# Finer-grained interleaving of score matmuls with the other steps in the static schedule of a fused cross-attention and MoE kernel

A Trainium2 kernel in raw Bass, reviewed for correctness before it was run.

## The reference

~~~python
import numpy as np
import jax
import jax.numpy as jnp
def _softmax(x, axis=-1):
    return jax.nn.softmax(x, axis=axis)
def _gelu(x):
    return jax.nn.gelu(x, approximate=True)
def _silu(x):
    return jax.nn.silu(x)
def _sigmoid(x):
    return jax.nn.sigmoid(x)
def _layernorm(x, axis=-1, eps=1e-05):
    m = jnp.mean(x, axis=axis, keepdims=True)
    v = jnp.var(x, axis=axis, keepdims=True)
    return (x - m) / jnp.sqrt(v + eps)
def _scatter_add(tgt, idx, src, axis=0):
    return tgt.at[idx].add(src)
def _segment_sum(src, seg, n):
    return jax.ops.segment_sum(src, seg, n)
kernel_name = 'mk_xattn_ffn_d1_seqx_r8_5d8995'
def setup_inputs(seed: int=0):
    np.random.seed(seed)
    _w = jnp.asarray
    def _rec_inputs():
        import jax
        import jax.numpy as jnp
        _rk = jax.random.key(seed)
        x = -0.0005207 + 1.001 * jax.random.normal(jax.random.fold_in(_rk, 1), (64, 64, 128), jnp.float32)
        _lenS = 64 - jax.random.randint(jax.random.fold_in(_rk, 7), (64,), 0, max(1, 64 // 4) + 1, jnp.int32)
        _lenS2 = 64 - jax.random.randint(jax.random.fold_in(_rk, 8), (64,), 0, max(1, 64 // 4) + 1, jnp.int32)
        _ctx_1024P = jax.random.normal(jax.random.fold_in(_rk, 11), (64, 16, 128), jnp.float32)
        _ctx_1024c = jax.random.dirichlet(jax.random.fold_in(_rk, 511), 0.3 * jnp.ones((16,), jnp.float32), (64, 64))
        _ctx_1024t = jnp.einsum('bsk,bkd->bsd', _ctx_1024c, _ctx_1024P)
        _ctx_1024t = _ctx_1024t * jax.lax.rsqrt(jnp.mean(jnp.square(_ctx_1024t)) + 1e-12) * 0.953939
        ctx_1024 = -0.000514642 + 1.00011 * (_ctx_1024t + 0.3 * jax.random.normal(jax.random.fold_in(_rk, 611), (64, 64, 128), jnp.float32))
        _validS = jnp.arange(64)[None, :] < _lenS[:, None]
        _validS2 = jnp.arange(64)[None, :] < _lenS2[:, None]
        _causal = jnp.tril(jnp.ones((64, 64), dtype=bool))
        mask_1xSxS2_bf1 = jnp.ones((1, 64, 64), dtype=bool)
        return (x, ctx_1024, mask_1xSxS2_bf1)
    x, ctx_1024, mask_1xSxS2_bf1 = _rec_inputs()
    def _L0_xattn_setup():
        import jax, jax.numpy as jnp
        import numpy as np
        import math
        H_SIZE = 128
        N_HEADS = 16
        D_K = H_SIZE // N_HEADS
        def sinusoidal_pe(d_model, max_length):
            pos = jnp.arange(max_length, dtype=jnp.float32)[:, None]
            theta = pos / 10000.0 ** (jnp.arange(0, d_model, 2, dtype=jnp.float32) / d_model)
            pe = jnp.stack([jnp.sin(theta), jnp.cos(theta)], axis=-1).reshape(max_length, d_model)
            return pe
        def left_shift(x):
            L = x.shape[-2]
            M = x.shape[-1] - L
            flat = x.reshape(x.shape[:-2] + (-1,))
            i = jnp.arange(L)[:, None]
            j = jnp.arange(M)[None, :]
            idx = 2 * L - 1 + i * (M + L - 1) + j
            out = flat[..., idx]
            keep = j - i <= M - L
            return jnp.where(keep, out, jnp.zeros((), dtype=x.dtype))
        key = jax.random.key(seed)
        ks = jax.random.split(key, 12)
        B, T, S = (1, 256, 256)
        s = 1.0 / math.sqrt(H_SIZE)
        inp = {'q': jax.random.normal(ks[0], (B, T, H_SIZE), jnp.float32), 'k': jax.random.normal(ks[1], (B, S, H_SIZE), jnp.float32), 'v': jax.random.normal(ks[2], (B, S, H_SIZE), jnp.float32), 'mask': jnp.ones((B, T, S), dtype=bool), 'w_q': jax.random.normal(ks[3], (H_SIZE, H_SIZE), jnp.float32) * s, 'w_k': jax.random.normal(ks[4], (H_SIZE, H_SIZE), jnp.float32) * s, 'w_v': jax.random.normal(ks[5], (H_SIZE, H_SIZE), jnp.float32) * s, 'w_p': jax.random.normal(ks[6], (H_SIZE, H_SIZE), jnp.float32) * s, 'w_o': jax.random.normal(ks[7], (H_SIZE, H_SIZE), jnp.float32) * s, 'b_u': jax.random.uniform(ks[8], (N_HEADS, D_K), jnp.float32, -s, s), 'b_v': jax.random.uniform(ks[9], (N_HEADS, D_K), jnp.float32, -s, s)}
        return inp
    _L0_xattn_all = _L0_xattn_setup()
    _L0_xattn_in = {k: v for k, v in _L0_xattn_all.items() if k in ('w_q', 'w_k', 'w_v', 'w_p', 'w_o', 'b_u', 'b_v')}
    del _L0_xattn_all
    def _L0_ffn_setup():
        import jax, jax.numpy as jnp
        import numpy as np
        H = 128
        I = 128
        E = 8
        key = jax.random.key(seed)
        ks = jax.random.split(key, 8)
        s = 0.02
        x = jax.random.normal(ks[0], (4, 256, H), dtype=jnp.float32)
        Wg = jax.random.normal(ks[1], (H, E), dtype=jnp.float32) * s
        bg = jnp.zeros((E,), dtype=jnp.float32)
        W1 = jax.random.normal(ks[2], (E, H, I), dtype=jnp.float32) * s
        b1 = jnp.zeros((E, I), dtype=jnp.float32)
        W2 = jax.random.normal(ks[3], (E, I, H), dtype=jnp.float32) * s
        b2 = jnp.zeros((E, H), dtype=jnp.float32)
        return {'x': x, 'Wg': Wg, 'bg': bg, 'W1': W1, 'b1': b1, 'W2': W2, 'b2': b2}
    _L0_ffn_all = _L0_ffn_setup()
    _L0_ffn_in = {k: v for k, v in _L0_ffn_all.items() if k in ('Wg', 'bg', 'W1', 'b1', 'W2', 'b2')}
    del _L0_ffn_all
    return {'x': x, 'ctx_1024': ctx_1024, 'mask_1xSxS2_bf1': mask_1xSxS2_bf1, 'L0_xattn_w_q': _L0_xattn_in['w_q'], 'L0_xattn_w_k': _L0_xattn_in['w_k'], 'L0_xattn_w_v': _L0_xattn_in['w_v'], 'L0_xattn_w_p': _L0_xattn_in['w_p'], 'L0_xattn_w_o': _L0_xattn_in['w_o'], 'L0_xattn_b_u': _L0_xattn_in['b_u'], 'L0_xattn_b_v': _L0_xattn_in['b_v'], 'L0_ffn_Wg': _L0_ffn_in['Wg'], 'L0_ffn_bg': _L0_ffn_in['bg'], 'L0_ffn_W1': _L0_ffn_in['W1'], 'L0_ffn_b1': _L0_ffn_in['b1'], 'L0_ffn_W2': _L0_ffn_in['W2'], 'L0_ffn_b2': _L0_ffn_in['b2']}
def reference(x, ctx_1024, mask_1xSxS2_bf1, L0_xattn_w_q, L0_xattn_w_k, L0_xattn_w_v, L0_xattn_w_p, L0_xattn_w_o, L0_xattn_b_u, L0_xattn_b_v, L0_ffn_Wg, L0_ffn_bg, L0_ffn_W1, L0_ffn_b1, L0_ffn_W2, L0_ffn_b2):
    import jax
    import jax.numpy as jnp
    def _L0_xattn_ref(q, k, v, mask, w_q, w_k, w_v, w_p, w_o, b_u, b_v):
        import jax, jax.numpy as jnp
        import numpy as np
        import math
        H_SIZE = 128
        N_HEADS = 16
        D_K = H_SIZE // N_HEADS
        def sinusoidal_pe(d_model, max_length):
            pos = jnp.arange(max_length, dtype=jnp.float32)[:, None]
            theta = pos / 10000.0 ** (jnp.arange(0, d_model, 2, dtype=jnp.float32) / d_model)
            pe = jnp.stack([jnp.sin(theta), jnp.cos(theta)], axis=-1).reshape(max_length, d_model)
            return pe
        def left_shift(x):
            L = x.shape[-2]
            M = x.shape[-1] - L
            flat = x.reshape(x.shape[:-2] + (-1,))
            i = jnp.arange(L)[:, None]
            j = jnp.arange(M)[None, :]
            idx = 2 * L - 1 + i * (M + L - 1) + j
            out = flat[..., idx]
            keep = j - i <= M - L
            return jnp.where(keep, out, jnp.zeros((), dtype=x.dtype))
        b, t, _ = q.shape
        s = k.shape[1]
        qh = (q @ w_q).reshape(b, t, N_HEADS, D_K).transpose(0, 2, 1, 3)
        kh = (k @ w_k).reshape(b, s, N_HEADS, D_K).transpose(0, 2, 1, 3)
        vh = (v @ w_v).reshape(b, s, N_HEADS, D_K).transpose(0, 2, 1, 3)
        pe = sinusoidal_pe(H_SIZE, 2 * s)[::-1].astype(q.dtype)
        ph = (pe @ w_p).reshape(2 * s, N_HEADS, D_K).transpose(1, 0, 2)
        ac = jnp.einsum('bhtd,bhsd->bhts', qh + b_u[None, :, None, :], kh)
        bd = jnp.einsum('bhtd,hmd->bhtm', qh + b_v[None, :, None, :], ph)
        bd = left_shift(bd)
        scores = (ac + bd) / math.sqrt(D_K)
        scores = jnp.where(mask[:, None, :, :], scores, jnp.float32(-jnp.inf))
        attn = jax.nn.softmax(scores, axis=-1)
        out = jnp.einsum('bhts,bhsd->bthd', attn, vh).reshape(b, t, H_SIZE)
        return out @ w_o
    def _L0_ffn_ref(x, Wg, bg, W1, b1, W2, b2):
        import jax, jax.numpy as jnp
        import numpy as np
        H = 128
        I = 128
        E = 8
        B, S, Hd = x.shape
        xf = x.reshape(-1, Hd)
        logits = xf @ Wg + bg
        gates = jax.nn.softmax(logits, axis=-1)
        idx = jnp.argmax(gates, axis=-1)
        h = jax.nn.gelu(jnp.einsum('th,ehi->tei', xf, W1) + b1, approximate=False)
        y = jnp.einsum('tei,eih->teh', h, W2) + b2
        out = jnp.take_along_axis(y, idx[:, None, None], axis=1)[:, 0, :]
        return out.reshape(B, S, Hd)
    x = x + _L0_xattn_ref(_layernorm(x, axis=-1), ctx_1024, ctx_1024, mask_1xSxS2_bf1, L0_xattn_w_q, L0_xattn_w_k, L0_xattn_w_v, L0_xattn_w_p, L0_xattn_w_o, L0_xattn_b_u, L0_xattn_b_v)
    x = x + _L0_ffn_ref(_layernorm(x, axis=-1), L0_ffn_Wg, L0_ffn_bg, L0_ffn_W1, L0_ffn_b1, L0_ffn_W2, L0_ffn_b2)
    return x
_drawn_inputs = setup_inputs
def setup_inputs(seed=0):
    import zlib
    import numpy as np
    out = dict(_drawn_inputs(seed))
    spreads = {'L0_ffn_bg': (0.0, 0.1), 'L0_ffn_b1': (0.0, 0.8), 'L0_ffn_b2': (0.0, 0.1)}
    factors = {'L0_xattn_b_u': 3.86, 'L0_xattn_b_v': 8.0}
    for name, (base, spread) in spreads.items():
        noise = np.random.default_rng([zlib.crc32(name.encode()), seed]).standard_normal(out[name].shape)
        drawn = base * np.exp(spread * noise) if base else spread * noise
        out[name] = jnp.asarray(drawn.astype(out[name].dtype))
    for name, factor in factors.items():
        out[name] = (out[name] * factor).astype(out[name].dtype)
    return out
~~~

## The kernel before

This version passed the check below.

Parts that the change does not touch are left out, as marked.

~~~python
from contextlib import ExitStack
import concourse.bass as bass
from concourse import mybir
F32 = mybir.dt.float32
BF16 = mybir.dt.bfloat16
U8 = mybir.dt.uint8
ALU = mybir.AluOpType
ACT = mybir.ActivationFunctionType
AX = mybir.AxisListType.X
B, T, D = 64, 64, 128
H, DK = 16, 8
HP = H // 2
E = 8
GB = 16
G = B // GB
GT = GB * T
HT = GT // 2
TT = HT // 128
NT = GT // 128
IH = 16
NM = H // 4
NQ = G * NM
NU = 2 * NQ
EPS = 1e-5
SCALE = float(DK) ** -0.5
NEG = 1e30
Q_PART = (0, 0, 0, 1, 1, 2)
K_PART = (0, 1, 2, 0, 1, 0)
NS = len(Q_PART)
RUNS_K = ((0, 3, 0, 1), (3, 2, 0, 1), (5, 1, 0, 1))
RUNS_Q = ((0, 3, 0, 0), (3, 2, 1, 0), (5, 1, 2, 0))
KC = NS * 2 * DK
KB = KC + 6
VW = DK + 1
def schedule():
    GAP = (0, None)
    def front(k):
        items = []
        for hf in range(2):
            items += [(0, ("load", k, hf)), (0, ("ln1", k, hf)), (9, ("cT", k, hf)), GAP, (9, ("xT", k, hf)),
                      (9, ("k", k, hf)), GAP, (9, ("q", k, hf)), (14, ("v", k, hf)), GAP]
        return items + [(0, ("stack", k))]
    def post(k):
        items = [(0, ("norm", k, hf)) for hf in range(2)] + [GAP]
        for hf in range(2):
            items += [(0, ("load_x1", k, hf)), (9, ("aT", k, hf)), GAP, (14, ("proj", k, hf)), (0, ("ln2", k, hf)),
                      GAP, GAP, (9, ("x2T", k, hf)), GAP, (5, ("gate", k, hf)), GAP, (5, ("ohT", k, hf)), GAP]
            items += [(3, ("sel", k, hf, e)) for e in range(3)]
            items += [(0, ("pick", k, hf, "up", e)) for e in range(2)] + [GAP]
            for e in range(E):
                if e + 3 < E:
                    items.append((3, ("sel", k, hf, e + 3)))
                if e + 2 < E:
                    items.append((0, ("pick", k, hf, "up", e + 2)))
                items.append((9, ("up", k, hf, e)))
            items.append((2, ("gelu", k, hf)))
            items += [(0, ("pick", k, hf, "down", e)) for e in range(2)] + [GAP]
            for e in range(E):
                if e + 2 < E:
                    items.append((0, ("pick", k, hf, "down", e + 2)))
                items.append((9, ("down", k, hf, e)))
            items += [(2, ("y", k, hf)), GAP, (9, ("out", k, hf))]
        return items
    def fill(out, items, share):
        cost = 0
        while items and cost < share:
            c, item = items.pop(0)
            if item is None:
                break
            out.append(item)
            cost += c
    def worth(items):
        return sum(c for c, _ in items)
    out = []
    for _, item in front(0):
        if item == ("xT", 0, 0):
            out.append(("setup", 0))
        if item == ("v", 0, 0):
            out.append(("zeros", 0))
        if item is not None:
            out.append(item)
    for g in range(G + 1):
        ahead = front(g + 1) if g + 1 < G else []
        behind = post(g - 1) if g else []
        if g == G:
            out += [("shift", NU - 1), ("pv", NQ - 1)] + [item for _, item in behind if item]
            break
        slots = 4 * NM
        for s in range(slots):
            u, half = 2 * NM * g + s // 2, s % 2
            out.append(("scores", u, half))
            if half == 0 and u % 2 and u >= 3:
                out.append(("pv", (u - 3) // 2))
            if half == 1 and u:
                out.append(("shift", u - 1))
            fill(out, ahead, worth(ahead) / max(slots * 3 // 4 - s, 1))
            if s >= 2:
                fill(out, behind, worth(behind) / (slots - s))
            if half == 1:
                out.append(("rows", u))
        out += [item for _, item in ahead + behind if item]
    return out
MISC = ("xT", "cT", "q", "k", "v", "aT", "proj", "x2T", "gate", "ohT", "sel", "out")
def xattn_moe_kernel(nc, x, ctx_in, mask, w_q, w_k, w_v, w_p, w_o, b_u, b_v, Wg, bg, W1, b1, W2, b2,
                     c_ident, c_pe, c_small, c_shift, c_perm, c_ones, out):
    steps = schedule()
    turn = {item: n for n, item in enumerate(i for i in steps if i[0] in MISC)}
    x_t = x.rearrange("(k b) t d -> k (b t) d", b=GB).rearrange("k (c n p) d -> (k c) p n d", c=2, p=128)
    c_t = ctx_in.rearrange("(k b) t d -> k (b t) d", b=GB).rearrange("k (c n p) d -> (k c) p n d", c=2, p=128)
    o_t = out.rearrange("(k b) t d -> k (b t) d", b=GB).rearrange("k (c n p) d -> (k c) p n d", c=2, p=128)
    q_dram = nc.dram_tensor("q_parts", (G, 3, D, GT), BF16, kind="Internal").ap()
    k_dram = nc.dram_tensor("k_parts", (G, 3, D, GT), BF16, kind="Internal").ap()
    p_dram = nc.dram_tensor("p_parts", (3, D, 128), BF16, kind="Internal").ap()
    c_dram = nc.dram_tensor("c_parts", (3, H, 128), BF16, kind="Internal").ap()
    ctx = ExitStack()
    with ctx:
        def sb(name, shape, dt=F32):
            return ctx.enter_context(nc.sbuf_tensor(name, shape, dt))
        def sem(name):
            return ctx.enter_context(nc.semaphore(name))
        ident = sb("ident", [128, 128])
        small = sb("small", [128, 64])
        head_of = small[:, 0:16]
        minus_lo = small[:, 16:17]
        shift_own = small[:, 17:49]
        order = small[:, 49:57]
        wq, wk, wv, wo = (sb(n, [128, 128]) for n in ("wq", "wk", "wv", "wo"))
        picked = sb("picked", [128, 4, HT])
        wq_in, wk_in, wp_in, wp = (picked[:, 0, 128 * i:128 * i + 128] for i in range(4))
        perm, pe_rev, shift_f = (picked[:, 1, 128 * i:128 * i + 128] for i in range(3))
        rev = picked[:, 2, 0:256].rearrange("p (a t) -> p a t", a=2)
        cst = picked[0:H, 3, 0:256].rearrange("p (a t) -> p a t", a=2)
        w1 = sb("w1", [128, E, 128])
        w2 = sb("w2", [128, E, 128])
        wg = sb("wg", [128, E])
# ... lines 136 to 140 left out
        mask_f = sb("mask_f", [128, 64])
        mask_neg = sb("mask_neg", [64, 2, 64], BF16)
        ident_h = sb("ident_h", [128, 128], BF16)
        shift_sel = sb("shift_sel", [128, 128], BF16)
        bias_diff = sb("bias_diff", [128, 1])
# ... lines 146 to 160 left out
        xn = sb("xn", [128, TT, D])
        xT = sb("xT", [128, HT])
        cT = sb("cT", [128, HT])
        qf = sb("qf", [128, HT])
        kf = sb("kf", [128, HT])
# ... lines 166 to 171 left out
        k_st = [sb(f"k_st{i}", [128, HP // 2, GT], BF16) for i in range(3)]
        val = [sb(f"val{i}", [128, GB, HP, 2 * VW]) for i in range(2)]
        colmax = sb("colmax", [128, 2, 32])
        rowmax = sb("rowmax", [128, 32])
        rowmax_h = sb("rowmax_h", [128, 32], BF16)
        shift_v = sb("shift_v", [128, 2, 32], BF16)
        shift_x = sb("shift_x", [128, 2, 2, 16, 32], BF16)
        prob = sb("prob", [128, 2, 2 * GB, T])
        att = sb("att", [128, NT, HP, 2 * VW])
        rden = sb("rden", [128, TT * H])
# ... lines 182 to 201 left out
        ps = ctx.enter_context(nc.psum_tensor("ps", [128, 8, 512], F32))
# ... lines 203 to 213 left out
        S = {n: sem("s_" + n) for n in names}
# ... lines 215 to 219 left out
        N_CONST = 11
# ... lines 221 to 225 left out
        def read_wait(eng, item):
            n = turn[item] if isinstance(item, tuple) else item
            eng.wait_ge(full[n % 2], n // 2 + 1)
            return misc[n % 2], free[n % 2]
        def pick(eng, done, what, c, e, n):
            eng.wait_ge(S["chosen"], E * c + e + 1)
            if what == "up":
                eng.wait_ge(S["x2T"], c + 1)
                src = x2T
            else:
                eng.wait_ge(S["hid"], c + 1)
                src = hid
            if n >= 2:
                m = n - 2
                half, kind, i = m // E, (m // (E // 2)) % 2, m % (E // 2)
                eng.wait_ge(S[("up", "down")[kind]], E * half + 2 * i + e % 2 + 1)
            eng.tensor_tensor(picked[:, 2 * (e % 2) + n % 2, :], src[:], chosen[:, e, :], ALU.mult).then_inc(done, 1)
        block = ctx.enter_context(nc.Block())
        @block.sync
        def _(sp):
# ... lines 246 to 258 left out
            for item in steps:
                what, k = item[0], item[1]
                if what == "load":
                    c = 2 * k + item[2]
                    if c:
                        sp.wait_ge(S["xn"], c * TT)
                        sp.dma_start(x_in[:], x_t[c]).then_inc(S["x_in"], 16)
                        sp.wait_ge(S["cT"], c)
                        sp.dma_start(c_in[:], c_t[c]).then_inc(S["c_in"], 16)
                    if c == 1:
# ... lines 269 to 288 left out
                elif what == "stack":
# ... lines 290 to 301 left out
                    for m in range(2):
                        n = 2 * k + m
                        if n >= 3:
                            sp.wait_ge(S["scored"], 2 * NM * (n - 2))
                        for h2 in range(2):
                            rows = slice(64 * m + 32 * h2, 64 * m + 32 * h2 + 32)
# ... lines 308 to 334 left out
        def _(pool):
            pool.memset(mhalf[:], -0.5).then_inc(S["mhalf"], 1)
            def inverse_root(c, stat, variance, scaled, root, suffix):
                pool.wait_ge(S["mv" + suffix], TT * (c + 1))
                if c:
                    pool.wait_ge(S["rstd" + suffix], c)
                    pool.wait_ge(S["xn" + suffix], TT * c)
                pool.tensor_scalar(scaled[:], variance, EPS, None, ALU.add).then_inc(S["vare" + suffix], 1)
                pool.wait_ge(S["vare" + suffix], c + 1)
                if c == 0:
# ... lines 345 to 378 left out
        def _(act):
            for item in steps:
                what, k = item[0], item[1]
                if what == "shift":
# ... lines 383 to 387 left out
                    for iq in range(2):
                        i = (2 * ih + iq) * IH
                        act.activation(prob[:, v % 2, :, i:i + IH], score[u % 2][iq].rearrange(
                            "p (hb i) -> p hb i", i=IH), ACT.Exp, scale=SCALE).then_inc(S["prob"], 1)
                    continue
                if what == "pv":
# ... lines 394 to 406 left out
                if what in ("xT", "cT"):
                    bank, done = read_wait(act, item)
                    if c:
                        act.wait_ge(S["q_done" if what == "xT" else "cT_used"], c)
                    act.activation((xT if what == "xT" else cT)[:], bank, ACT.Copy).then_inc(S[what], 1)
                    act.wait_ge(S[what], c + 1)
                    act.sem_inc(done, 1)
                elif what in ("q", "k"):
# ... lines 415 to 422 left out
                    if k and hf == 0:
                        act.wait_ge(S[what + "_out"], 16 * k)
                    act.activation(part[:, 0, cols], bank, func, **args).then_inc(S[what + "h"], 1)
                    act.wait_ge(S[what + "h"], c + 1)
                    act.sem_inc(done, 1)
                elif what == "v" :
                    bank, done = read_wait(act, item)
                    if k >= 2:
                        act.wait_ge(S["pv"], NM * (k - 1))
                    if c == 0:
                        act.wait_ge(S["val_zeroed"], 6)
# ... lines 434 to 443 left out
                elif what == "aT":
                    bank, done = read_wait(act, item)
                    if c:
                        act.wait_ge(S["proj_done"], c)
                    act.activation(aT[:], bank, ACT.Copy).then_inc(S["aT"], 1)
                    act.wait_ge(S["aT"], c + 1)
                    act.sem_inc(done, 1)
                elif what == "x2T":
                    bank, done = read_wait(act, item)
                    if c:
                        act.wait_ge(S["gated"], c)
                        act.wait_ge(S["picked_v"], E * (c - 1) + E // 2)
                        act.wait_ge(S["picked_p"], E * (c - 1) + E // 2)
                    act.activation(x2T[:], bank, ACT.Copy).then_inc(S["x2T"], 1)
                    act.wait_ge(S["x2T"], c + 1)
                    act.sem_inc(done, 1)
                elif what == "ohT":
                    bank, done = read_wait(act, item)
                    if c:
                        act.wait_ge(S["ffn_full"], 2 * c)
                    act.activation(ohT[:], bank[0:3 * E, :], ACT.Copy).then_inc(S["ohT"], 1)
                    act.wait_ge(S["ohT"], c + 1)
                    act.sem_inc(done, 1)
                elif what == "sel":
                    e = item[3]
                    bank, done = read_wait(act, item)
                    if c:
                        act.wait_ge(S["picked_p" if e % 2 else "picked_v"], E * (c - 1) + E // 2 + e // 2 + 1)
                    act.activation(chosen[:, e, :], bank, ACT.Copy).then_inc(S["chosen"], 1)
                    act.wait_ge(S["chosen"], E * c + e + 1)
# ... lines 474 to 486 left out
        def _(dve):
            dve.wait_ge(S["first_consts"], 16 * 4)
            def permute(dst, src):
                for hpar in range(2):
                    for mh in range(2):
                        o = dst[:, 64 * mh:64 * mh + 64].rearrange("k (r hpar ml) -> k hpar ml r", hpar=2, ml=2)
                        i = src[:, 64 * hpar + 32 * mh:64 * hpar + 32 * mh + 32].rearrange("k (ml r) -> k ml r", ml=2)
                        dve.tensor_copy(o[:, hpar, :, :], i).then_inc(S["w_perm"], 1)
            permute(wq, wq_in)
            permute(wk, wk_in)
            def setup():
# ... lines 498 to 500 left out
                dve.tensor_copy(b_perm[:], score[0][0][:, 0:2]).then_inc(S["b_perm"], 1)
                dve.tensor_copy(ident_h[:], ident[:]).then_inc(S["prep"], 1)
                dve.tensor_copy(shift_sel[:], shift_f).then_inc(S["prep"], 1)
                dve.tensor_copy(mask_f[:], mask_u[:]).then_inc(S["prep"], 1)
                dve.wait_ge(S["b_perm"], 1)
                dve.tensor_tensor(bias_diff[:], b_perm[:, 1:2], b_perm[:, 0:1], ALU.subtract).then_inc(S["prep"], 1)
                dve.wait_ge(S["prep"], 4)
                dve.tensor_scalar(bias_heads[:], head_of, bias_diff[:, 0:1], None, ALU.mult)\
                   .then_inc(S["bias_heads"], 1)
                for h2 in range(2):
                    dve.tensor_scalar(mask_neg[:, h2, :], mask_f[0:64, :], 1.0, NEG, ALU.subtract, ALU.mult)\
                       .then_inc(S["prep"], 1)
                dve.tensor_reduce(any_key[:, 0:1], mask_f[:], AX, ALU.max).then_inc(S["prep"], 1)
# ... lines 514 to 531 left out
                        dve.wait_ge(S["val_zeroed"], 3 * i + 1)
                        for hpar in range(2):
                            dve.memset(val[i][64 * hpar:64 * hpar + 64, :, :, hpar * VW + DK], 1.0)\
                               .then_inc(S["val_zeroed"], 1)
            def split(whole, rest, parts, done, n):
                dve.tensor_copy(parts[0], whole).then_inc(done, 1)
                dve.wait_ge(done, n + 1)
                dve.tensor_tensor(rest, whole, parts[0], ALU.subtract).then_inc(done, 1)
                dve.wait_ge(done, n + 2)
                dve.tensor_copy(parts[1], rest).then_inc(done, 1)
                dve.wait_ge(done, n + 3)
                dve.tensor_tensor(parts[2], rest, parts[1], ALU.subtract).then_inc(done, 1)
            def norm_stats(c, tiles, stat, agg, suffix):
                if c:
                    dve.wait_ge(S["xn" + suffix], TT * c)
                    dve.wait_ge(S["rstd" + suffix], c)
                for t in range(TT):
                    dve.bn_stats(stat[:, t, :], tiles(t)).then_inc(S["stats" + suffix], 1)
                for t in range(TT):
                    dve.wait_ge(S["stats" + suffix], TT * c + t + 1)
                    dve.bn_aggr(agg[:, t, :], stat[:, t, :]).then_inc(S["mv" + suffix], 1)
            def norm_apply(c, tiles, agg, root, dst, suffix):
                dve.wait_ge(S["rstd" + suffix], c + 1)
                dve.wait_ge(S["mv" + suffix], TT * (c + 1))
                for t in range(TT):
                    dve.tensor_scalar(dst[:, t, :], tiles(t), agg[:, t, 0:1], root[:, t:t + 1],
                                      ALU.subtract, ALU.mult).then_inc(S["xn" + suffix], 1)
            for item in steps:
                what, k = item[0], item[1]
                if what == "setup":
                    setup()
                    continue
                if what == "zeros":
                    zeros()
                    continue
                if what == "scores":
                    u = k
                    if u >= 2:
                        dve.wait_ge(S["rows"], u - 1)
                    for ih in (item[2],):
                        dve.wait_ge(S["scored"], 2 * u + ih + 1)
                        dve.tensor_reduce(colmax[:, u % 2, ih * 16:(ih + 1) * 16],
                                          score[u % 2][ih].rearrange("p (b i) -> p b i", i=32), AX, ALU.max,
                                          apply_transpose=True).then_inc(S["colmaxed"], 1)
                    continue
                if what == "rows":
                    u = k
                    dve.wait_ge(S["rows"], u + 1)
                    if u:
                        dve.wait_ge(S["shift_v"], u)
                    dve.tensor_reduce(rowmax[:], row_ps.rearrange("p (jh i) -> p i jh", jh=2), AX, ALU.max)\
                       .then_inc(S["rowmaxed"], 1)
                    dve.wait_ge(S["rowmaxed"], u + 1)
                    dve.tensor_copy(rowmax_h[:], rowmax[:]).then_inc(S["rowmax_h"], 1)
                    dve.wait_ge(S["rowmax_h"], u + 1)
                    if u >= 2:
                        dve.wait_ge(S["shift_x"], 2 * (u - 1))
                    dve.scalar_tensor_tensor(shift_v[:, u % 2, :], rowmax_h[:], minus_lo, rowmax[:],
                                             ALU.mult, ALU.add).then_inc(S["shift_v"], 1)
                    continue
                if len(item) < 3 or what in ("load", "load_x1"):
                    continue
                hf = item[2]
                c = 2 * k + hf
                cols = slice(hf * HT, (hf + 1) * HT)
                if what == "ln1":
                    dve.wait_ge(S["x_in"], 16 * (c + 1))
                    norm_stats(c, lambda t: x_in[:, t, :], stats, mv, "")
                    if c:
                        dve.wait_ge(S["xT_used"], c)
                    norm_apply(c, lambda t: x_in[:, t, :], mv, rstd, xn, "")
                elif what in ("q", "k"):
                    full_f, part, rest = (qf, q_part, r1q) if what == "q" else (kf, k_part, r1k)
                    dve.wait_ge(S[what + "f"], c + 1)
                    dve.wait_ge(S[what + "h"], c + 1)
                    if c:
                        dve.wait_ge(S[what + "l"], c)
                    dve.tensor_tensor(rest[:], full_f[:], part[:, 0, cols], ALU.subtract).then_inc(S["r1" + what], 1)
                    dve.wait_ge(S["r1" + what], c + 1)
                    if k and hf == 0:
                        dve.wait_ge(S[what + "_out"], 16 * k)
                    dve.tensor_copy(part[:, 1, cols], rest[:]).then_inc(S[what + "m"], 1)
                elif what == "norm":
                    dve.wait_ge(S["att"], NM * (k + 1))
                    sums = att[:, hf * TT:(hf + 1) * TT, :, :].rearrange("p n h (hpar v) -> p (n h hpar) v", hpar=2)
                    if c:
# ... lines 618 to 622 left out
                    for hpar in range(2):
                        dve.scalar_tensor_tensor(
                            att_n[:, hf, :, :].rearrange("p n (hpar h d) -> p n hpar h d", hpar=2, d=DK)[:, :, hpar, :, :],
                            att[:, hf * TT:(hf + 1) * TT, :, hpar * VW:hpar * VW + DK], any_key[:, 2:3],
                            rden[:].rearrange("p (n h hpar) -> p n h hpar", n=TT, hpar=2)[:, :, :, hpar]
                            .unsqueeze(3).broadcast_to([128, TT, HP, DK]), ALU.mult, ALU.mult)\
                           .then_inc(S["attn_n"], 1)
                elif what == "proj":
                    bank, done = read_wait(dve, item)
                    dve.wait_ge(S["x_res"], 16 * (c + 1))
# ... lines 633 to 637 left out
                    dve.sem_inc(done, 1)
                elif what == "ln2":
                    norm_stats(c, lambda t: x1[:, hf, t, :], stats2, mv2, "2")
                    if c:
                        dve.wait_ge(S["x2T"], c)
                    norm_apply(c, lambda t: x1[:, hf, t, :], mv2, rstd2, xn2, "2")
                elif what == "gate":
                    bank, done = read_wait(dve, item)
                    if c:
                        dve.wait_ge(S["onehot"], c)
                    else:
                        dve.wait_ge(S["late_consts"], 16 * 5)
                    dve.tensor_tensor(logit[:], bank[:, 0:TT * E].rearrange("p (n e) -> p n e", e=E),
                                      bg_row[:].unsqueeze(1).broadcast_to([128, TT, E]), ALU.add)\
                       .then_inc(S["logit"], 1)
                    dve.wait_ge(S["logit"], c + 1)
                    dve.sem_inc(done, 1)
                    dve.tensor_reduce(top[:], logit[:], AX, ALU.max).then_inc(S["top"], 1)
                    dve.wait_ge(S["top"], c + 1)
                    dve.tensor_tensor(is_top[:], logit[:], top[:].unsqueeze(2).broadcast_to([128, TT, E]),
                                      ALU.is_equal).then_inc(S["is_top"], 1)
                    dve.wait_ge(S["is_top"], c + 1)
                    dve.tensor_tensor(key[:], is_top[:], order.unsqueeze(1).broadcast_to([128, TT, E]),
                                      ALU.mult).then_inc(S["key"], 1)
                    dve.wait_ge(S["key"], c + 1)
                    dve.tensor_reduce(first[:], key[:], AX, ALU.max).then_inc(S["first"], 1)
                    dve.wait_ge(S["first"], c + 1)
                    if c:
                        dve.wait_ge(S["ohT"], c)
                    for s in range(3):
                        last = dve.tensor_tensor(onehot[:, :, s, :], key[:],
                                                 first[:].unsqueeze(2).broadcast_to([128, TT, E]), ALU.is_equal)
                    last.then_inc(S["onehot"], 1)
                elif what == "pick" and item[4] % 2 == 0:
                    kind, e = item[3:]
                    pick(dve, S["picked_v"], kind, c, e, (E // 2) * (2 * c + (kind == "down")) + e // 2)
                elif what == "out":
                    bank, done = read_wait(dve, item)
# ... lines 676 to 680 left out
        def _(pe):
            def setup():
                pe.wait_ge(S["consts"], 16 * N_CONST)
                pe.matmul(score[0][0][:, 0:2], perm, b_uv[:], start=True, stop=True).then_inc(S["b_ps"], 1)
                pe.wait_ge(S["w_perm"], 12)
                pe.matmul(score[0][1][:, 0:128], wp, pe_rev, start=True, stop=True).then_inc(S["ph_rev"], 1)
                pe.wait_ge(S["bias_heads"], 1)
                pe.wait_ge(S["rev"], 1)
                pe.matmul(score[1][0][0:H, 0:128], bias_heads[:], rev[:, 0, :], start=True, stop=True)\
                  .then_inc(S["ph_cst"], 1)
            def transposes(item, tiles, rows=128):
                bank, done = fill_wait(pe, item)
                for t in range(TT):
                    last = pe.transpose(bank[0:rows, t * 128:(t + 1) * 128], tiles(t), ident[:])
                return last, done
            def pv(v):
                g, m = divmod(v, NM)
                pe.wait_ge(S["prob"], 4 * (v + 1))
                pe.wait_ge(S["v_in"], 8 * (g + 1))
                pe.wait_ge(S["rowmaxed"], min(2 * v + 3, NU))
                if v:
                    pe.wait_ge(S["att"], v)
                for b in range(GB):
                    r = 64 * (b % 2)
                    for h2 in range(2):
                        at = ((b // 2) * 2 + h2) * 2 * VW
                        last = pe.matmul(pv_ps[r:r + 64, at:at + 2 * VW], prob[:, v % 2, h2 * GB + b, :],
                                         val[g % 2][:, b, 2 * m + h2, :], start=True, stop=True)
                last.then_inc(S["pv"], 1)
            for item in steps:
                what, k = item[0], item[1]
                if what == "setup":
                    setup()
                elif what == "scores":
                    u = k
                    v, ih = divmod(u, 2)
                    n, ml = divmod(v, NM // 2)
                    m = v % NM
                    if ih == 0 and ml == 0 and item[2] == 0:
                        pe.wait_ge(q_in[n % 3], 16 * 6 * (n // 3 + 1))
                        pe.wait_ge(k_in[n % 3], 16 * 6 * (n // 3 + 1))
                    if u == 0 and item[2] == 0:
                        pe.wait_ge(S["prep"], 7)
                        pe.wait_ge(S["rev"], 2)
                        pe.wait_ge(S["pos_in"], 16 * 13)
                        pe.wait_ge(S["ones"], 16 * 3)
                    if u >= 2:
                        pe.wait_ge(S["prob"], 2 * (u - 2) + item[2] + 1)
                    qs, ks = q_st[n % 3], k_st[n % 3]
                    for iq in (item[2],):
                        bank = score[u % 2][iq]
                        i0 = (2 * ih + iq) * IH
                        rows = [bank[64 * hpar:64 * hpar + 64, :].rearrange("p (h2 b i) -> p h2 b i", h2=2, b=GB)
                                for hpar in range(2)]
                        query = [qs[:, 2 * hpar + ml, :, :].rearrange("p h2 (b t) -> p h2 b t", b=GB)
                                 for hpar in range(2)]
                        for b in range(GB):
                            for hpar in range(2):
                                pe.matmul(rows[hpar][:, :, b, :], ks[0:KC, 2 * hpar + ml, b * T:(b + 1) * T],
                                          query[hpar][0:KC, :, b, i0:i0 + IH], start=(b == 0), stop=False,
                                          skip_group_check=True)
                        for i in range(IH):
                            t = T - 1 - i0 - i
                            for hpar in range(2):
                                pe.matmul(rows[hpar][:, :, :, i], pos[0:KB, 4 * (m // 2) + 2 * hpar + ml, t:t + T],
                                          query[hpar][0:KB, :, :, i0 + i], start=False, stop=False,
                                          skip_group_check=True)
                        pe.matmul(bank, mask_neg[:].rearrange("p a j -> p (a j)"),
                                  ident_h[0:64, i0:i0 + IH].unsqueeze(1).broadcast_to([64, 2 * GB, IH]),
                                  start=False, stop=True, skip_group_check=True).then_inc(S["scored"], 1)
                elif what == "rows":
                    u = k
                    pe.wait_ge(S["colmaxed"], 2 * (u + 1))
                    if u >= 3:
                        pe.wait_ge(S["att"], (u - 1) // 2)
                    for h2 in range(2):
                        r = slice(64 * h2, 64 * h2 + 64)
                        for part in range(2):
                            o = slice(64 * h2 + 32 * part, 64 * h2 + 32 * part + 32)
                            last = pe.matmul(row_ps[o, :], colmax[r, u % 2, :], ident[r, r], start=True, stop=True)
                    last.then_inc(S["rows"], 1)
                elif what == "pv":
                    pv(k)
                elif what == "shift":
                    u = k
                    pe.wait_ge(S["shift_x"], 2 * (u + 1))
                    for ih in range(2):
                        last = pe.matmul(score[u % 2][ih], shift_sel[:], shift_x[:, u % 2, ih, :, :], start=False,
                                         stop=True, skip_group_check=True)
                    last.then_inc(S["shifted"], 1)
                elif what in ("load", "load_x1", "stack", "ln1", "ln2", "norm", "zeros", "pick"):
                    pass
                else:
                    hf = item[2]
                    c = 2 * k + hf
                    if what == "xT":
                        pe.wait_ge(S["xn"], TT * (c + 1))
                        if c == 0:
                            pe.wait_ge(S["first_consts"], 16 * 4)
                        last, done = transposes(item, lambda t: xn[:, t, :])
                        last.then_inc(done, 1)
                        pe.wait_ge(done, turn[item] // 2 + 1)
                        pe.sem_inc(S["xT_used"], 1)
                    elif what == "cT":
                        pe.wait_ge(S["c_in"], 16 * (c + 1))
                        last, done = transposes(item, lambda t: c_in[:, t, :])
                        last.then_inc(done, 1)
                    elif what == "q":
                        bank, done = fill_wait(pe, item)
                        pe.wait_ge(S["xT"], c + 1)
                        if c == 0:
                            pe.wait_ge(S["w_perm"], 8)
                        pe.matmul(bank, wq[:], xT[:], start=True, stop=True).then_inc(done, 1)
                        pe.wait_ge(done, turn[item] // 2 + 1)
                        pe.sem_inc(S["q_done"], 1)
                    elif what == "k":
                        bank, done = fill_wait(pe, item)
                        pe.wait_ge(S["cT"], c + 1)
                        pe.matmul(bank, wk[:], cT[:], start=True, stop=True).then_inc(done, 1)
                    elif what == "v":
                        bank, done = fill_wait(pe, item)
                        for t in range(TT):
                            last = pe.matmul(bank[:, t * 128:(t + 1) * 128], cT[:, t * 128:(t + 1) * 128], wv[:],
                                             start=True, stop=True)
                        last.then_inc(done, 1)
                        pe.wait_ge(done, turn[item] // 2 + 1)
                        pe.sem_inc(S["cT_used"], 1)
                    elif what == "aT":
                        pe.wait_ge(S["attn_n"], 2 * (c + 1))
                        last, done = transposes(item, lambda t: att_n[:, hf, t, :])
                        last.then_inc(done, 1)
                        pe.wait_ge(done, turn[item] // 2 + 1)
                        pe.sem_inc(S["aT_used"], 1)
                    elif what == "proj":
                        bank, done = fill_wait(pe, item)
                        pe.wait_ge(S["aT"], c + 1)
                        if c == 0:
                            pe.wait_ge(S["late_consts"], 16 * 5)
                        for t in range(TT):
                            last = pe.matmul(bank[:, t * 128:(t + 1) * 128], aT[:, t * 128:(t + 1) * 128], wo[:],
                                             start=True, stop=True)
                        last.then_inc(done, 1)
                        pe.wait_ge(done, turn[item] // 2 + 1)
                        pe.sem_inc(S["proj_done"], 1)
                    elif what == "x2T":
                        pe.wait_ge(S["xn2"], TT * (c + 1))
                        last, done = transposes(item, lambda t: xn2[:, t, :])
                        last.then_inc(done, 1)
                    elif what == "gate":
                        bank, done = fill_wait(pe, item)
                        pe.wait_ge(S["x2T"], c + 1)
                        for t in range(TT):
                            last = pe.matmul(bank[:, t * E:(t + 1) * E], x2T[:, t * 128:(t + 1) * 128], wg[:],
# ... lines 834 to 841 left out
                    elif what == "sel":
                        e = item[3]
                        bank, done = fill_wait(pe, item)
                        pe.wait_ge(S["ohT"], c + 1)
                        pe.matmul(bank, ident_h[0:E, e:e + 1].broadcast_to([E, 128]), ohT[0:E, :], start=True, stop=True).then_inc(done, 1)
                    elif what in ("up", "down"):
                        e = item[3]
                        n = (E // 2) * (2 * c + (what == "down")) + e // 2
                        pe.wait_ge(S["picked_p" if e % 2 else "picked_v"], n + 1)
                        if e == 0:
                            if what == "down":
# ... lines 853 to 855 left out
                        pe.matmul(ffn_ps, (w1 if what == "up" else w2)[:, e, :], picked[:, 2 * (e % 2) + n % 2, :],
                                  start=(e == 0), stop=False).then_inc(S[what], 1)
                    elif what in ("gelu", "y"):
                        if c == 0 and what == "gelu":
# ... lines 860 to 891 left out
_INS = ["x", "ctx_1024", "mask_1xSxS2_bf1", "L0_xattn_w_q", "L0_xattn_w_k", "L0_xattn_w_v", "L0_xattn_w_p",
        "L0_xattn_w_o", "L0_xattn_b_u", "L0_xattn_b_v", "L0_ffn_Wg", "L0_ffn_bg", "L0_ffn_W1", "L0_ffn_b1",
        "L0_ffn_W2", "L0_ffn_b2"]
def kernel(**inputs):
# ... lines 896 to 901 left out
    def give(name, a):
        arrays[name] = a
        args.append(nc.dram_tensor(name, a.shape, _mybir.dt.from_np(a.dtype), kind="ExternalInput").ap())
# ... lines 905 to 909 left out
    args.append(nc.dram_tensor("out_0_dram", (B, T, D), _mybir.dt.float32, kind="ExternalOutput").ap())
# ... lines 911 to 914 left out
~~~

## The change

Each half-unit of score work, formerly one step, is cut into four parts: two of eight content matmul pairs and two of eight positional ones, with the mask matmul closing the last. The schedule therefore has 64 slots per group instead of 16, so projection, FFN and gating steps can be dropped between smaller bursts of score matmuls and TensorE waits less. `PV_AT` and `SHIFT_AT` place the `pv` and `shift` steps inside a unit's eight slots, and `GAP` becomes three slots so that the spacing between dependent steps stays similar in time.

~~~diff
--- before.py
+++ after.py
@@ -20,8 +20,9 @@
 IH = 16
 NM = H // 4
 NQ = G * NM
 NU = 2 * NQ
+PV_AT, SHIFT_AT = 5, 7
 EPS = 1e-5
 SCALE = float(DK) ** -0.5
 NEG = 1e30
 Q_PART = (0, 0, 0, 1, 1, 2)
@@ -32,35 +33,36 @@
 KC = NS * 2 * DK
 KB = KC + 6
 VW = DK + 1
 def schedule():
-    GAP = (0, None)
+    GAP = 3 * [(0, None)]
     def front(k):
         items = []
         for hf in range(2):
-            items += [(0, ("load", k, hf)), (0, ("ln1", k, hf)), (9, ("cT", k, hf)), GAP, (9, ("xT", k, hf)),
-                      (9, ("k", k, hf)), GAP, (9, ("q", k, hf)), (14, ("v", k, hf)), GAP]
+            items += [(0, ("load", k, hf)), (0, ("ln1", k, hf)), (9, ("cT", k, hf))] + GAP + [(9, ("xT", k, hf)),
+                      (9, ("k", k, hf))] + GAP + [(9, ("q", k, hf)), (14, ("v", k, hf))] + GAP
         return items + [(0, ("stack", k))]
     def post(k):
-        items = [(0, ("norm", k, hf)) for hf in range(2)] + [GAP]
+        items = [(0, ("norm", k, hf)) for hf in range(2)] + GAP
         for hf in range(2):
-            items += [(0, ("load_x1", k, hf)), (9, ("aT", k, hf)), GAP, (14, ("proj", k, hf)), (0, ("ln2", k, hf)),
-                      GAP, GAP, (9, ("x2T", k, hf)), GAP, (5, ("gate", k, hf)), GAP, (5, ("ohT", k, hf)), GAP]
+            items += [(0, ("load_x1", k, hf)), (9, ("aT", k, hf))] + GAP + [(14, ("proj", k, hf)), (0, ("ln2", k, hf))]
+            items += GAP + GAP + [(9, ("x2T", k, hf))] + GAP + [(5, ("gate", k, hf))] + GAP + [(5, ("ohT", k, hf))]
+            items += GAP
             items += [(3, ("sel", k, hf, e)) for e in range(3)]
-            items += [(0, ("pick", k, hf, "up", e)) for e in range(2)] + [GAP]
+            items += [(0, ("pick", k, hf, "up", e)) for e in range(2)] + GAP
             for e in range(E):
                 if e + 3 < E:
                     items.append((3, ("sel", k, hf, e + 3)))
                 if e + 2 < E:
                     items.append((0, ("pick", k, hf, "up", e + 2)))
                 items.append((9, ("up", k, hf, e)))
             items.append((2, ("gelu", k, hf)))
-            items += [(0, ("pick", k, hf, "down", e)) for e in range(2)] + [GAP]
+            items += [(0, ("pick", k, hf, "down", e)) for e in range(2)] + GAP
             for e in range(E):
                 if e + 2 < E:
                     items.append((0, ("pick", k, hf, "down", e + 2)))
                 items.append((9, ("down", k, hf, e)))
-            items += [(2, ("y", k, hf)), GAP, (9, ("out", k, hf))]
+            items += [(2, ("y", k, hf))] + GAP + [(9, ("out", k, hf))]
         return items
     def fill(out, items, share):
         cost = 0
         while items and cost < share:
@@ -84,20 +86,20 @@
         behind = post(g - 1) if g else []
         if g == G:
             out += [("shift", NU - 1), ("pv", NQ - 1)] + [item for _, item in behind if item]
             break
-        slots = 4 * NM
+        slots = 16 * NM
         for s in range(slots):
-            u, half = 2 * NM * g + s // 2, s % 2
-            out.append(("scores", u, half))
-            if half == 0 and u % 2 and u >= 3:
+            u, half, part = 2 * NM * g + s // 8, s // 4 % 2, s % 4
+            if s % 8 == PV_AT and u % 2 and u >= 3:
                 out.append(("pv", (u - 3) // 2))
-            if half == 1 and u:
+            if s % 8 == SHIFT_AT and u:
                 out.append(("shift", u - 1))
+            out.append(("scores", u, half, part))
             fill(out, ahead, worth(ahead) / max(slots * 3 // 4 - s, 1))
-            if s >= 2:
+            if s >= 8:
                 fill(out, behind, worth(behind) / (slots - s))
-            if half == 1:
+            if s % 8 == 7:
                 out.append(("rows", u))
         out += [item for _, item in ahead + behind if item]
     return out
 MISC = ("xT", "cT", "q", "k", "v", "aT", "proj", "x2T", "gate", "ohT", "sel", "out")
@@ -564,8 +566,10 @@
                 if what == "zeros":
                     zeros()
                     continue
                 if what == "scores":
+                    if item[3] != 3:
+                        continue
                     u = k
                     if u >= 2:
                         dve.wait_ge(S["rows"], u - 1)
                     for ih in (item[2],):
@@ -715,40 +719,41 @@
                     u = k
                     v, ih = divmod(u, 2)
                     n, ml = divmod(v, NM // 2)
                     m = v % NM
-                    if ih == 0 and ml == 0 and item[2] == 0:
+                    if ih == 0 and ml == 0 and item[2:] == (0, 0):
                         pe.wait_ge(q_in[n % 3], 16 * 6 * (n // 3 + 1))
                         pe.wait_ge(k_in[n % 3], 16 * 6 * (n // 3 + 1))
-                    if u == 0 and item[2] == 0:
+                    if u == 0 and item[2:] == (0, 0):
                         pe.wait_ge(S["prep"], 7)
                         pe.wait_ge(S["rev"], 2)
                         pe.wait_ge(S["pos_in"], 16 * 13)
                         pe.wait_ge(S["ones"], 16 * 3)
-                    if u >= 2:
+                    if u >= 2 and item[3] == 0:
                         pe.wait_ge(S["prob"], 2 * (u - 2) + item[2] + 1)
                     qs, ks = q_st[n % 3], k_st[n % 3]
-                    for iq in (item[2],):
+                    for iq, part in (item[2:],):
                         bank = score[u % 2][iq]
                         i0 = (2 * ih + iq) * IH
                         rows = [bank[64 * hpar:64 * hpar + 64, :].rearrange("p (h2 b i) -> p h2 b i", h2=2, b=GB)
                                 for hpar in range(2)]
                         query = [qs[:, 2 * hpar + ml, :, :].rearrange("p h2 (b t) -> p h2 b t", b=GB)
                                  for hpar in range(2)]
-                        for b in range(GB):
+                        for b in range(part * GB // 2, (part + 1) * GB // 2) if part < 2 else ():
                             for hpar in range(2):
                                 pe.matmul(rows[hpar][:, :, b, :], ks[0:KC, 2 * hpar + ml, b * T:(b + 1) * T],
                                           query[hpar][0:KC, :, b, i0:i0 + IH], start=(b == 0), stop=False,
                                           skip_group_check=True)
-                        for i in range(IH):
+                        for i in range((part - 2) * IH // 2, (part - 1) * IH // 2) if part >= 2 else ():
                             t = T - 1 - i0 - i
                             for hpar in range(2):
                                 pe.matmul(rows[hpar][:, :, :, i], pos[0:KB, 4 * (m // 2) + 2 * hpar + ml, t:t + T],
                                           query[hpar][0:KB, :, :, i0 + i], start=False, stop=False,
                                           skip_group_check=True)
-                        pe.matmul(bank, mask_neg[:].rearrange("p a j -> p (a j)"),
-                                  ident_h[0:64, i0:i0 + IH].unsqueeze(1).broadcast_to([64, 2 * GB, IH]),
-                                  start=False, stop=True, skip_group_check=True).then_inc(S["scored"], 1)
+                        if part == 3:
+                            pe.matmul(bank, mask_neg[:].rearrange("p a j -> p (a j)"),
+                                      ident_h[0:64, i0:i0 + IH].unsqueeze(1).broadcast_to([64, 2 * GB, IH]),
+                                      start=False, stop=True, skip_group_check=True).then_inc(S["scored"], 1)
                 elif what == "rows":
                     u = k
                     pe.wait_ge(S["colmaxed"], 2 * (u + 1))
                     if u >= 3:
~~~

## The check

The check is the build for the chip, then a run in the instruction-level simulator with its race detector on. The run must end, and the outputs must be finite and agree with the reference within bounds. The ways it can end:

A. it passes
B. a data race: two accesses to the same memory (SBUF, PSUM or DRAM) that nothing orders, a PSUM bank conflict among them
C. a semaphore race: a wait that different increments can meet, or an increment or clear that is not ordered with a wait and can change what the wait sees
D. deadlock or hang: instructions wait on each other for ever, whether the build finds the cycle, the simulator stops, or the run times out
E. NaN or inf turns up in an output or on the way
F. wrong values: finite, but they differ from the reference by more than the check allows
G. a read of memory that was never written or still holds another tile's data, or an access out of bounds
H. the build refuses the kernel: no space, an operand or instruction that the hardware rules do not allow, or a check of the builder such as low-precision accumulation
I. the chip stops the program with an error

## The review, before the run

Constants: G = 4, NM = 4, NU = 32. Each group has 64 slots, eight per unit `u`. Every engine walks the same `steps` list in order. The schedule is therefore free of deadlock if each wait is met by a step at or before its own position.

**Score banks.** `start=(b == 0)` occurs only in part 0, and the mask matmul with `scored` only in part 3, so `scored` still rises twice per unit. The `prob` wait sits at part 0 of each half, and later parts follow in PE order. `shift(u-1)` now falls before part 3, but it writes the other parity's banks. Safe.

**DVE `scores`.** It skips parts 0 to 2 and reduces once per half, so `colmaxed` still reaches 2(u+1). Safe.

**`pv` against `rows`.** `pv(v)` stays between `rows(2v+2)` and `rows(2v+3)`, so the `rowmaxed` wait of 2v+3 and the `att` wait of (u-1)//2 still fit. `prob` for `pv(v)` comes from `shift(2v+1)` in unit 2v+2, which is earlier. Safe.

**Operand waits and indices.** The `q_in`, `k_in`, `prep` and `pos_in` waits sit at `(0, 0)`, ahead of every use. Ranges 0–7 and 8–15 cover `b`, and likewise `i`. Unpacking `item[2:]` gives half and part. No shapes, dtypes or arithmetic change.

**Front items.** In `front`, `ln1` precedes `xT`, and `cT` precedes `k` and `v`. `stack` has zero worth and is emitted after the loop, ahead of the next group's scores. Safe.

**Post items: the place that deserves the least trust.** `norm` on DVE waits `dve.wait_ge(S["att"], NM * (k + 1))`. For k = 0 that is 4. `att` rises once per `pv`, as PE's own `pe.wait_ge(S["att"], v)` implies, so `pv(3)` must have run and been evacuated.

`pv(3)` is emitted at u = 9, which is in group 1. With `s % 8 == PV_AT` that is s = 13. The fill of `behind = post(0)` opens at `if s >= 8`. In the old schedule the opening slot s = 2 emitted `pv(3)` before its fill, so `norm` always followed it.

The new fills of `behind` go as follows:
- s = 8: `norm(0,0)` and `norm(0,1)` cost 0, then the first gap entry breaks.
- s = 9 and s = 10: one gap entry each.
- s = 11: the worth is 2 × 223 = 446 and the share is 446/53 ≈ 8.4. `load_x1` (cost 0) and then `aT(0,0)` (cost 9) are emitted.
- s = 13: `pv(3)` is emitted.

PE thus reaches `aT(0,0)` before `pv(3)`, and stops at `pe.wait_ge(S["attn_n"], 2 * (c + 1))`, which needs 2. Only the DVE `norm` raises `attn_n`, and DVE stands at `norm` with `att` at 3. `att` reaches 4 only after PE issues `pv(3)`, which lies behind `aT` in PE's stream. ScalarE is caught as well: its `aT` step waits on the filled misc bank before its own `pv(3)` step.

The cycle is PE `aT` → DVE `norm` → ScalarE `att` → PE `pv(3)` → PE `aT`. It does not depend on timing.

DVE would also hold up `scores(9,0,3)` at s = 11, since it sits in `norm`. That alone would be only a stall, because `pv(3)` does not need it. Placing `aT` before `pv(3)` closes the loop. Opening the fill at s ≥ 13, where `pv(3)` is emitted before the fill, would remove it.

Group 0 has no `behind` items, and nothing before u = 9 changes dependencies, so no earlier race or wrong operand is apparent. The three-slot gaps also leave post work to be emitted after the loop, which costs only time.

Chances: A 2%, B 1%, C 1%, D 94%, E 0%, F 1%, G 0%, H 1%, I 0%.

Forecast: D.

## The result

The version deadlocked.

~~~text
DeadlockException: Deadlock detected!
simulate(): machine quiescent with 12 timeline(s) still parked — deadlock:
  core 0 I-1001: parked on DeviceAcquire { device: Engine { engine: Activation, component: WAIT_STAGE }, role: OTHER, parts: DeviceParts { mask: 65535, mode: 0 } }
  core 0 I-192: parked on SemWait { wait: SyncWait { sync_type: semaphore, id: 187, ant_name: Some("s_y_out"), wait_mode: sem_ge_imm, wait_value: Some(1), wait_reg: None }, receive_overhead_ns: 0 }
  core 0 I-2067: parked on SemWait { wait: SyncWait { sync_type: semaphore, id: 161, ant_name: Some("s_att"), wait_mode: sem_ge_imm, wait_value: Some(4), wait_reg: None }, receive_overhead_ns: 7 }
  core 0 I-2069: parked on DeviceAcquire { device: Engine { engine: DVE, component: WAIT_STAGE }, role: OTHER, parts: DeviceParts { mask: 65535, mode: 0 } }
  core 0 I-2070: parked on DeviceAcquire { device: Engine { engine: DVE, component: WAIT_STAGE }, role: OTHER, parts: DeviceParts { mask: 65535, mode: 0 } }
  core 0 I-2072: parked on DeviceAcquire { device: Engine { engine: DVE, component: WAIT_STAGE }, role: OTHER, parts: DeviceParts { mask: 65535, mode: 0 } }
  core 0 I-387: parked on SemWait { wait: SyncWait { sync_type: semaphore, id: 135, ant_name: Some("s_qm"), wait_mode: sem_ge_imm, wait_value: Some(5), wait_reg: None }, receive_overhead_ns: 8 }
  core 0 I-4781: parked on SemWait { wait: SyncWait { sync_type: semaphore, id: 163, ant_name: Some("s_attn_n"), wait_mode: sem_ge_imm, wait_value: Some(2), wait_reg: None }, receive_overhead_ns: 12 }
  core 0 I-996: parked on SemWait { wait: SyncWait { sync_type: semaphore, id: 160, ant_name: Some("s_pv"), wait_mode: sem_ge_imm, wait_value: Some(4), wait_reg: None }, receive_overhead_ns: 8 }
  core 0 I-997: parked on DeviceAcquire { device: Engine { engine: Activation, component: WAIT_STAGE }, role: OTHER, parts: DeviceParts { mask: 65535, mode: 0 } }
  core 0 I-998: parked on DeviceAcquire { device: Engine { engine: Activation, component: WAIT_STAGE }, role: OTHER, parts: DeviceParts { mask: 65535, mode: 0 } }
  core 0 I-999: parked on DeviceAcquire { device: Engine { engine: Activation, component: WAIT_STAGE }, role: OTHER, parts: DeviceParts { mask: 65535, mode: 0 } }
  Core 0: DVE waits for ACT, ACT waits for PE, PE waits for DVE.
  Core 0: DVE is stuck at I-2067 (Reciprocal, kernel.py:623): s_att (Sem161) is 3 and must be >= 4. ACT I-1007 (Activation, kernel.py:400) would add 1, but comes 7 instructions after I-996, where ACT is stuck; 12 more instructions would add to it.
[cut]
~~~

## The repair

A later version passed the same check. Against the failing version:

~~~diff
--- before.py
+++ after.py
@@ -90,19 +90,19 @@
         slots = 16 * NM
         for s in range(slots):
             u, half, part = 2 * NM * g + s // 8, s // 4 % 2, s % 4
             if s % 8 == PV_AT and u % 2 and u >= 3:
                 out.append(("pv", (u - 3) // 2))
             if s % 8 == SHIFT_AT and u:
                 out.append(("shift", u - 1))
             out.append(("scores", u, half, part))
             fill(out, ahead, worth(ahead) / max(slots * 3 // 4 - s, 1))
-            if s >= 8:
+            if s > 8 + PV_AT:
                 fill(out, behind, worth(behind) / (slots - s))
             if s % 8 == 7:
                 out.append(("rows", u))
         out += [item for _, item in ahead + behind if item]
     return out
 MISC = ("xT", "cT", "q", "k", "v", "aT", "proj", "x2T", "gate", "ohT", "sel", "out")
 def xattn_moe_kernel(nc, x, ctx_in, mask, w_q, w_k, w_v, w_p, w_o, b_u, b_v, Wg, bg, W1, b1, W2, b2,
                      c_ident, c_pe, c_small, c_shift, c_perm, c_ones, out):
     steps = schedule()
~~~

## Why

The fault lies in two lines of `schedule()` that no longer agree. `pv` is emitted at `if s % 8 == PV_AT and u % 2 and u >= 3:` with `PV_AT` 5. Post-processing of the previous group may begin at `if s >= 8:`. The old threshold `s >= 2` marked the same unit, but there `pv` was appended before the fill in that very slot. Now `pv` comes five slots after the threshold.

Take group g = 1, unit u = 9, slots 8 to 15. `pv((9-3)//2)` is `pv(3)`, at s = 13. `front(2)` is worth 100 and `post(0)` is worth 446. Tracing `fill` gives this order, which every engine follows:

- s = 8: `norm(0,0)`, `norm(0,1)`, then a gap entry ends the fill.
- s = 9: `q(2,0)` and a gap entry. s = 10: `v(2,0)` and a gap entry.
- s = 11: `load_x1`, then `aT(0,0)`, since 446/53 is about 8.4 and `aT` costs 9.
- s = 13: `pv(3)`.

The waits, each placed in its engine's own order:

- DVE stands at `norm(0,0)`, at `dve.wait_ge(S["att"], NM * (k + 1))`, which needs 4. The message agrees: `s_att (Sem161) is 3 and must be >= 4`.
- ScalarE stands at `v(2,0)`. For k = 2, `act.wait_ge(S["pv"], NM * (k - 1))` needs 4. Its own `pv(3)` step, which would raise `att` to 4, comes later.
- PE has passed `v(2,0)` and stands at `aT(0,0)`, at `pe.wait_ge(S["attn_n"], 2 * (c + 1))`, which needs 2. Its `pv(3)` comes later.

So DVE waits for ScalarE's `att`, ScalarE for PE's `pv`, and PE for DVE's `attn_n`. That is the tool's cycle.

The message alone does not say which step the parked `s_pv` wait belongs to. The list does. `aT(0,0)` precedes `pv(3)` on ScalarE too and needs the bank that PE never fills, so ScalarE cannot have reached `pv(3)`. `v(2,0)` is the only earlier step in the printed code that waits for `pv` at 4. The wait of `s_qm` for 5 follows from the stopped DVE, because `q(2,0)` comes after `norm(0,0)` in its stream.

The repair is one line: `if s > 8 + PV_AT:`. The first post fill is now at s = 14, after `pv(3)`. The position is the same in every later group, since u = 8g + 1 emits `pv(4g - 1)` at s = 13. `norm` and `aT` then follow the last `pv` they depend on, so PE issues `pv(3)` without needing DVE's `norm`. This removes the cycle rather than silencing the check, and the run passed.

The repair does not move the front items. `v(2,0)` is still at s = 10, ahead of `pv(3)`, so ScalarE's wait there remains, but PE is free to reach `pv(3)`. That wait was therefore a link in the reported cycle and not enough to hang by itself. Removing it alone would not help: ScalarE would stop at `aT(0,0)` instead (not run).

The four-way split of the score matmuls, the `item[3]` test on DVE and the moved `prob` wait are unchanged by the repair and are not links in the cycle. The tripled `GAP` shifts where `aT` and the front items fall but does not cause the inversion: with a single gap entry `aT(0,0)` would be emitted at s = 9, still before `pv(3)` (traced, not run).

Not settled: the ScalarE `pv` lines are left out, and so is the code behind the parked `s_y_out` wait, so its part is not traced. Opening the fill at `s >= 13` should also work, since `pv` is appended before the fill in that slot (not run).

## On a chip

The kernel would hang on a chip too: the three waits and their order are fixed in the instruction streams, so no timing can satisfy them, and the run would end in a timeout. This rests on the code and on the Trainium skill's page on debugging hangs, which names an unsatisfiable set of semaphore waits as a cause; nothing was run on a chip.

## The review in hindsight

The letter and the cause were right. The deciding step was emitting the list slot by slot with real numbers: the worth of 446, the gap entries at s = 8 to 10, `aT(0,0)` at s = 11 and `pv(3)` at s = 13. Setting `NM * (k + 1)` against that order gave the cycle, and its proposed threshold is one slot earlier than the repair's.

One real flaw concerns ScalarE. The review wrote "its `aT` step waits on the filled misc bank before its own `pv(3)` step". That order is right, but ScalarE does not get so far: the run shows it parked on `s_pv` at 4, which the list places one step earlier, at `v(2,0)`.

The paragraph "Front items" closed with "Safe" after checking the order within `front` and the place of `stack`. It did not place `v(2,0)` against `pv(3)`. The printed `act.wait_ge(S["pv"], NM * (k - 1))` gives 4 for k = 2, and the same `fill` trace of `ahead` puts `v(2,0)` at s = 10, before `pv(3)`. That is a second inversion. It proved harmless once PE was free, but that needed an argument.

## What to carry to other kernels

When a static schedule shared by several engines is re-sliced, rewrite each threshold in terms of the event it stands for, and check that every consumer is still emitted after its last producer. List the emitted order around each group boundary and compare it with the semaphore values that the steps wait for. A step ahead of its producer may be no more than a stall if the producer's engine can still reach and finish the producer; it becomes a deadlock when that engine must first pass a step that depends, directly or through other engines, on the waiter.
